# A change to a kernel

A Trainium2 kernel in raw Bass. Each change is traced through the code before it is run; then its result is given, and at the end why.

## The inputs

From the reference program:

~~~python
kernel_name = 'mk_gnn_ffn_d1_gnn_r8_0ffe34'
~~~

The reference program's inputs, by name, type and shape:

~~~text
x: float32 [6250, 256]
src: int32 [100000]
dst: int32 [100000]
L0_gnn_W: float32 [256, 256]
L0_gnn_att_src: float32 [8, 32]
L0_gnn_att_dst: float32 [8, 32]
L0_gnn_bias: float32 [256]
L0_gnn_ln_scale: float32 [256]
L0_gnn_ln_bias: float32 [256]
L0_ffn_W_gat: float32 [256, 16]
L0_ffn_att_src: float32 [4, 4]
L0_ffn_att_dst: float32 [4, 4]
L0_ffn_b_gat: float32 [16]
L0_ffn_ln_gamma: float32 [16]
L0_ffn_ln_beta: float32 [16]
L0_ffn_W1: float32 [4, 256, 512]
L0_ffn_b1: float32 [4, 512]
L0_ffn_W2: float32 [4, 512, 256]
L0_ffn_b2: float32 [4, 256]
L0_ffn_edge_index: int32 [2, 131072]
~~~

## The kernel

This version passes the check below. Parts that the changes do not touch are left out, as marked.

~~~python
import concourse.bass as bass
from concourse import mybir
from contextlib import ExitStack
N = 6250
T = 49
NP = T * 128
D = 256
BLK = 128
CH = 4
NSL = 4
CG = 8
HB = 512
# ... lines 13 to 19 stand in the diff
    def one(self):
        self.n += 1
        return self.sem, 1
    def now(self):
        return self.sem, self.n
class Graph:
    pass
def build(nc, x_d, src_d, dst_d, W_d, as_d, ad_d, bias_d, lns_d, lnb_d, Wg_d, gas_d, gad_d, bg_d, gam_d, bet_d,
# ... lines 28 to 32 left out
    X = mybir.AxisListType.X
    ctx = ExitStack()
    with ctx:
# ... lines 36 to 43 left out
        flags = sb("flags", [1, 16], i32)
# ... lines 45 to 67 left out
        J2, K2, NC2, W2 = g2.J, g2.K, g2.NCH, g2.W
        NG1 = NC1 // CG
        SECT = list(range(52, NC2 // W2, 2)) + [NC2 // W2]
        NSEC = len(SECT) - 1
# ... lines 72 to 77 left out
        Y_d = nc.dram_tensor("Y", (25, 4, 128, 2 * D), f32).ap()
        big = sb("big", [128, (T + 1) * g1.R])
        x_f = sb("x_sb", [128, T * D])
        x_sb = x_f[:, :].rearrange("p (t d) -> p t d", d=D)
        acc1 = big[:, :].rearrange("p (t r) -> p t r", r=g1.R)
        acc2f = sb("acc2", [128, (T + 1) * g2.AR])
        acc2 = acc2f[:, :].rearrange("p (t r) -> p t r", r=g2.AR)
        xT = acc1
        early = sb("early", [128, 4608])
# ... lines 87 to 96 left out
        gB = sb("gB", [128, 3, 16])
# ... lines 98 to 106 left out
        epsc = sb("epsc", [128, 1])
# ... lines 108 to 126 left out
        Gb = sb("Gb", [128, NSL, CH, g1.R])
# ... lines 128 to 181 left out
        W1s = early[:, 0:2048].rearrange("p (w k f) -> p w k f", w=2, k=2)
        W2s = early[:, 2048:4096].rearrange("p (w f d) -> p w f d", w=2, f=4)
        Gt2 = [z.rearrange("p (c r) -> p c r", r=g2.P) for z in (g1.dl[:, 0:512], g1.tab[:, 0:512], early[:, 4096:4608])]
        Mb = [z.bitcast(b16).rearrange("p (c w r) -> p c w r", w=3, c=W2) for z in (g1.tmf[:, 0:960], iota16[:, 128:1088])]
        S2 = Sall[:, 0:2048].bitcast(b16).rearrange("p (s c n) -> p s c n", s=2, c=W2)
# ... lines 187 to 192 left out
        z2 = [z.rearrange("p s c h -> p (s c h)")[:, 0:64].rearrange("p (c h) -> p c h", h=4) for z in (zb, zc)]
        hh = Gb[:, :, :, :].rearrange("p s c r -> p (s c r)")[:, 0:4096].rearrange("p (s f n) -> p s f n", s=2, f=4)
        Yb = [z.rearrange("p (t d) -> p t d", t=2)
              for z in (idx1f[:, 0:512], idx1f[:, 512:1024], idx1f[:, 1024:1536])]
# ... lines 197 to 204 stand in the diff
        s_c, s_v, s_stage, s_cnt, p_tot, s_pair, p_flag, s_flag, s_fold = sems(
            "s_c s_v s_stage s_cnt p_tot s_pair p_flag s_flag s_fold")
        a_rs, s_mv, s_nb, a_xn, p_tr, v_xT, a_xT, p_ft, a_hc, v_tw = sems("a_rs s_mv s_nb a_xn p_tr v_xT a_xT p_ft a_hc v_tw")
        s_pk, p_pk, s_map, p_map, s_ready, s_tab = sems("s_pk p_pk s_map p_map s_ready s_tab")
# ... lines 209 to 215 left out
        s_bF, v_mk, p_mk, s_dg, p_tot2, s_tm2, s_tails, s_base, p_ps, v_pk = sems(
            "s_bF v_mk p_mk s_dg p_tot2 s_tm2 s_tails s_base p_ps v_pk")
        s_lane, v_bv, a_av, p_pl, s_idx2 = sems("s_lane v_bv a_av p_pl s_idx2")
        l_x2 = sems("l_x2_0 l_x2_1 l_x2_2 l_x2_3 l_x2_4")
        s_xz, a_x1, v_f, a_eu, v_st, a_ln, v_l, s_raw = sems("s_xz a_x1 v_f a_eu v_st a_ln v_l s_raw")
        s_self, a_self, s_start2 = sems("s_self a_self s_start2")
        names2 = "v_st v_oh a_tw p_ad v_z a_ex v_ms p_sm v_wh v_ad"
        main2 = dict(zip(names2.split(), sems(" ".join(n + "2" for n in names2.split()))))
        tail2 = dict(zip(names2.split(), sems(" ".join(n + "z" for n in names2.split()))))
        main2["l_g"], tail2["l_g"] = sems("l_gg0 l_gg1 l_gg2"), sems("l_gz0 l_gz1 l_gz2")
        main2["l_dr"], tail2["l_dr"] = sems("l_dq0 l_dq1"), sems("l_dz0 l_dz1")
        p_d2, a_d2, l_d2 = sems("p_d2 a_d2 l_d2")
        l_w1, l_y = sems("l_w10 l_w11"), sems("l_y0 l_y1 l_y2")
# ... lines 229 to 234 stand in the diff
            for b in range(T):
                yield 500, [("cmask", b)]
            for n in range(4):
                yield 3000, [("offsets", n)]
# ... lines 239 to 253 left out
        for cost, step in sort_order():
            sort_steps.append(step)
# ... lines 256 to 259 left out
        for step, t in zip(sort_steps, due):
            sort_slots[min(t * FILL1 // spent, FILL1)].extend(step)
        MAPAT = next(n for n, ops in enumerate(sort_slots) if ("tails",) in ops) // CG + 3
        def sort_at(n):
            return sort_slots[n] if n < len(sort_slots) else []
        def ffn_order():
# ... lines 266 to 276 left out
            for bi in range(len(blk)):
                turns = ([up(bi + 1)] if bi + 1 < len(blk) else []) + [down(bi)]
                while turns:
                    for one in list(turns):
                        step = next(one, None)
                        if step is None:
                            turns.remove(one)
                        else:
                            yield step
# ... lines 286 to 294 stand in the diff
        for bi, (_, gi) in enumerate(blk):
            for j in range(groups[gi][1]):
                downs[(bi, j)] = len(downs)
        last_down = {bi: downs[(bi, groups[gi][1] - 1)] for bi, (_, gi) in enumerate(blk)}
        stores, slot_of = {}, {}
        ny = 0
        for (bi, j), n in downs.items():
# ... lines 302 to 314 left out
        def sp_ffn(sp, op):
            if op[0] == "weights":
                ei = op[1]
                s = ei % 2
                if ei >= 2:
                    sp.wait_ge(p_up, 4 * 13 * (ei - 1))
                else:
                    sp.wait_ge(s_tab, 2)
                    sp.wait_ge(a_hc, 2 * T)
                    sp.wait_ge(p_ft, 2 * T)
                    sp.wait_ge(l_h[0], 16 * 49)
                    sp.wait_ge(l_h[1], 16 * 49)
                sp.dma_start(W1s[:, s, :, :], W1_d[ei].rearrange("(k p) f -> p k f", p=128)).then_inc(l_w1[s], 16)
                if ei >= 2:
                    sp.wait_ge(p_dn, last_down[13 * (ei - 1) - 1] + 1)
                sp.dma_start(W2s[:, s, :, :], W2_d[ei].rearrange("(f p) d -> p f d", p=128)).then_inc(l_w1[s], 16)
            if op[0] == "down":
                _, bi, j = op
                n = downs[(bi, j)]
                if n in stores:
                    ei, gi = blk[bi]
                    t0, nt = groups[gi]
                    ti, k, sl = t0 + j, (1 if nt == 1 else 2), stores[n]
                    sp.wait_ge(v_y, n + 1)
                    sp.dma_start(Y_d[ti // 2, ei, :, 0:k * D], Yb[sl][:, 0:k, :].rearrange("p t d -> p (t d)")).then_inc(l_y[sl], 16)
# ... lines 340 to 345 left out
        def sp_edges2(sp, m, lo, hi, base, fill):
            nf = 0
            sp_rows2(sp, m, 2 * lo, base)
            sp_rows2(sp, m, 2 * lo + 1, base)
            for i in range(lo, hi + 2):
                for u in range(4):
                    if u in (1, 2) and i + 1 < hi:
                        sp_rows2(sp, m, 2 * i + 1 + u, base)
                    for k in range(CH):
                        if fill:
                            for op in ffn_at(nf):
                                sp_ffn(sp, op)
                            nf += 1
        def sync_program(sp):
# ... lines 360 to 364 left out
            for k in range(4):
                sp.dma_start(x_sb[:, 12 * k:12 * k + 12, :], xv[:, 12 * k:12 * k + 12, :]).then_inc(l_x, 16)
            sp.wait_ge(s_stage, 4)
            sp.dma_start(x_sb[0:N - 48 * 128, 48, :], x_d[48 * 128:N, :]).then_inc(l_x, 16)
            slow = dict(allow_slow_non_contiguous=True)
            sp.dma_start(Wt, W_d.rearrange("(k p) n -> p k n", p=128), **slow).then_inc(l_w, 16)
            sp.dma_start(Wx1[:, :, 0:D], W_d.rearrange("(k p) n -> p k n", p=128), **slow).then_inc(l_w, 16)
# ... lines 372 to 405 left out
            sp.free_register(reg)
# ... lines 407 to 421 left out
            for k in range(4):
                sp.dma_start(x_sb[:, 12 * k:12 * k + 12, :], xv[:, 12 * k:12 * k + 12, :]).then_inc(l_x2[k], 16)
            sp.wait_ge(s_xz, 1)
            sp.dma_start(x_sb[0:N - 48 * 128, 48, :], x_d[48 * 128:N, :]).then_inc(l_x2[4], 16)
# ... lines 426 to 432 left out
            sp_true_peaks(sp, g2, 3, 1 + 1)
            sp_ffn(sp, ("weights", 0))
            sp_ffn(sp, ("weights", 1))
            sp.wait_ge(l_d2, 32)
# ... lines 437 to 472 stand in the diff
            sp.wait_ge(l_o, 16 * 25)
        def sp_true_peaks(sp, q, flagged, ready):
            reg = sp.alloc_register(f"sp_peak{q.n}")
            sp.wait_ge(s_flag, flagged)
            sp.load([reg], flags[0:1, q.n:q.n + 1])
            with sp.If_ne(reg, 0):
                sp.wait_ge(s_ready, ready)
                sp.dma_start(q.asrc.rearrange("(t p) h -> p t h", p=128), asall[:, :, 0:q.H]).then_inc(l_ta[q.n - 1], 16)
            sp.free_register(reg)
        def g_true_peaks(g, q, flagged, ready):
            reg = g.alloc_register(f"g_peak{q.n}")
            rows = (big if q.n == 1 else early)[:, 0:q.NCH * q.H].rearrange("p (c h) -> p c h", h=q.H)
            g.wait_ge(s_flag, flagged)
            g.load([reg], flags[0:1, q.n:q.n + 1])
            with g.If_ne(reg, 0):
# ... lines 488 to 493 left out
            g.free_register(reg)
        def g_edges2(g, m, lo, hi, base):
            for i in range(lo, hi):
                s, r = i % 3, i - base
                if r >= 3:
                    g.wait_ge(m["v_ms"], 6 * (r - 2))
                for k in range(W2):
                    c = i * W2 + k
                    g.indirect_dma_start(out=Gt2[s][:, k, :], out_offset=None, in_=g2.table,
                                         in_offset=bass.IndirectOffsetOnAxis(ap=g2.idx[:, c:c + 1], axis=0)).then_inc(m["l_g"][s], 16)
        def pool_program(g):
# ... lines 505 to 509 left out
            g.memset(epsc[:, :], 1e-5).then_inc(s_c, 1)
            g.wait_ge(s_c, 4)
            for out, op in ((ident, ALU.is_equal), (tri, ALU.is_gt), (ident16, ALU.is_equal)):
                g.affine_select(out=out[:, :], in_=ones[:, :], compare_op=op, fill=0.0, base=0, pattern=[[1, 128]],
                                channel_multiplier=-1).then_inc(s_c, 1)
            g.affine_select(out=rmask[:, :], in_=ones[:, 0:1], compare_op=ALU.is_gt, fill=0.0, base=N - 48 * 128,
# ... lines 516 to 522 left out
            reg = g.alloc_register("g_flag0")
            g.wait_ge(s_flag, 1)
            g.load([reg], flags[0:1, 0:1])
            with g.If_ne(reg, 0):
# ... lines 527 to 533 left out
            g.free_register(reg)
# ... lines 535 to 543 left out
                    g.indirect_dma_start(out=G1[:, i % 2, k, :], out_offset=None, in_=g1.table,
                                         in_offset=bass.IndirectOffsetOnAxis(ap=g1.idx[:, c:c + 1], axis=0)).then_inc(l_g[i % 2], 16)
            g_true_peaks(g, g2, 3, 2)
            g.wait_ge(s_tab, 2)
# ... lines 548 to 561 stand in the diff
                if m >= 2:
                    a.wait_ge(p_tr, m - 1)
                a.activation(xn[:, i % 2, :], x_sb[:, i, :], ACT.Identity, scale=rs[:, i:i + 1], bias=nb[:, i:i + 1]).then_inc(a_xn, 1)
            if q is g2 and 0 <= i - 1 < T:
                m1 = m - 1
                a.wait_ge(p_tr, m1 + 1)
                a.copy(xT[:, i - 1, 0:256].rearrange("p (k n) -> p k n", k=2),
                       pbank[m1 % 2][:, 0:256].rearrange("p (k n) -> p k n", k=2)).then_inc(a_xT, 1)
# ... lines 570 to 575 left out
        def a_sort(a, op):
            if op[0] == "onehots":
# ... lines 578 to 583 left out
                a.activation(Ad[n], iota16[:, 0:128], ACT.Abs, scale=-1.0, bias=laneF[:, j:j + 1]).then_inc(a_av, 1)
                a.wait_ge(a_av, 2 * j + 1)
                a.activation(Av[n], Ad[n], ACT.Relu, scale=nuF[:, j:j + 1], bias=uF[:, j:j + 1]).then_inc(a_av, 1)
        def a_ffn(a, op):
            if op[0] == "up" and op[3] == 1:
                _, bi, f, _ = op
                ei, gi = blk[bi]
                n, nt, b = 4 * bi + f, groups[gi][1], 5 + (4 * bi + f) % 2
                a.wait_ge(p_up, n + 1)
                if bi >= 2:
                    a.wait_ge(p_dn, last_down[bi - 2] + 1)
                a.activation(hh[:, bi % 2, f, 0:nt * 128], pbank[b][:, 0:nt * 128], ACT.Gelu,
                             bias=b1c[:, ei, f:f + 1]).then_inc(a_gel, 1)
        def a_edges2(a, m, lo, hi, base, fill, tag):
            regs = [a.alloc_register(f"acr{tag}_{k}") for k in range(W2)]
            nf = 0
            def tables(i, u):
                r = i - base
                if u == 0:
                    a.load(regs, g2.tm[0:1, i * W2:i * W2 + W2])
                    if r >= 2:
                        a.wait_ge(m["p_ad"], 4 * (r - 2) + 4)
                for k in range(u * CH, u * CH + CH):
                    t = a.copy(tabw[:, i % 2, 24 * k:24 * k + 24],
                               tab3f[:, bass.ds(a.snap(regs[k], min_val=0, max_val=T * 24), 24)])
                t.then_inc(m["a_tw"], 1)
            for u in range(4):
                tables(lo, u)
            for i in range(lo, hi + 2):
                for u in range(4):
                    if u == 0 and lo <= i - 1 < hi:
                        r = i - 1 - base
                        a.wait_ge(m["v_z"], 4 * r + 4)
                        a.activation(Gt2[(i - 1) % 3][:, :, 16:20], z2[(i - 1) % 2], ACT.Exp).then_inc(m["a_ex"], 1)
                    if i + 1 < hi:
                        tables(i + 1, u)
                    for k in range(CH):
                        if fill:
                            for op in ffn_at(nf):
                                a_ffn(a, op)
                            nf += 1
            for r in regs:
                a.free_register(r)
        def scalar_program(a):
            a.wait_ge(s_c, 9)
            a.wait_ge(s_mv, 1)
            a.activation(rs1[:, 0:T], mv1[:, 0:T, 1], ACT.Sqrt, bias=epsc[:, :]).then_inc(a_rs, 1)
# ... lines 631 to 633 left out
            for i in range(NG1 + 1):
                if i >= 1:
                    e = i - 1
                    a.wait_ge(v_z, 4 * e + 4)
                    a.activation(G1[:, e % 2, :, 256:264], z1b[:, e % 2, :, :], ACT.Exp).then_inc(a_ex, 1)
# ... lines 639 to 646 left out
            for h, (kn, rows) in enumerate(((4, 128), (4, 128), (1, NC2 - 1024))):
# ... lines 648 to 650 left out
            for i in range(T + 2):
                if i < T:
                    a.wait_ge(l_x2[i // 12], 16)
                    if i >= 2:
                        a.wait_ge(v_f, 5 * (i - 2) + 3)
                    a.activation(xn[:, i % 2, :], x_sb[:, i, :], ACT.Identity, scale=rs1[:, i:i + 1],
                                 bias=nb1[:, i:i + 1]).then_inc(a_x1, 1)
                    a.wait_ge(v_f, v_f_at("u", i))
                    a.activation(fold[:, i % 2, :], acc1[:, i, 0:256], ACT.Exp).then_inc(a_eu, 1)
            a.wait_ge(s_mv, 2)
            a.activation(rs2[:, 0:T], mv2[:, 0:T, 1], ACT.Sqrt, bias=epsc[:, :]).then_inc(a_rs, 1)
            a.wait_ge(s_nb, 2)
            for i in range(T + BT + 3):
                if i < T:
                    u = acc1[:, i, 0:256]
                    a.activation(u, u, ACT.Identity, scale=rs2[:, i:i + 1], bias=nb2[:, i:i + 1]).then_inc(a_ln, 1)
                if 0 <= i - 1 < T and ((i - 1) % BT == BT - 1 or i == T):
# ... lines 668 to 670 left out
                    a.activation(rs3[:, lo:i], mv3[:, lo:i, 1], ACT.Sqrt, bias=epsc[:, :]).then_inc(a_rs, 1)
# ... lines 672 to 677 left out
            a.activation(acc2[:, 0:T, 16:20], small4[:, :].rearrange("p (t h) -> p t h", h=4), ACT.Exp).then_inc(a_self, 1)
            a.wait_ge(s_start2, 1)
            for step in ffn_steps[0:PRE2]:
                for op in step:
# ... lines 682 to 713 stand in the diff
        sc4 = late2[:, 784:980].rearrange("p (t c) -> p t c", t=T)
# ... lines 715 to 720 stand in the diff
                        [("st",  i - 2), None, ("ag", i - 2)] if 0 <= i - 2 < T else []]
                for k in range(3):
                    for r in rows:
# ... lines 724 to 733 left out
        def p_features(pe, q, Wx, i, m):
# ... lines 735 to 745 left out
            if 0 <= i - 1 < T:
                i1, m1 = i - 1, m - 1
                if q is g1:
                    pe.wait_ge(v_xT, m1 + 1)
                    if m1 == 0:
                        pe.wait_ge(s_fold, 1)
                else:
                    pe.wait_ge(a_xT, m1 + 1 - T)
                if m1 >= 2:
                    pe.wait_ge(v_tw, m1 - 1)
                col = xT[:, i1, 0:256].rearrange("p (k n) -> p k n", k=2) if q is g2 else xTb[:, i1 % 2, :, :]
                for k in range(2):
                    t = pe.matmul(pbank[2 + m1 % 2][:, 0:M], col[:, k, :], Wx[:, k, :], start=k == 0, stop=k == 1)
# ... lines 759 to 817 left out
        def p_ffn(pe, op):
            if op[0] == "up":
                _, bi, f, k = op
                ei, gi = blk[bi]
                t0, nt = groups[gi]
                n, w, b = 4 * bi + f, ei % 2, 5 + (4 * bi + f) % 2
                if k == 0:
                    if f == 0 and gi == 0:
                        pe.wait_ge(l_w1[w], 32 * (ei // 2 + 1))
                    if n >= 2:
                        pe.wait_ge(a_gel, n - 1)
                t = pe.matmul(pbank[b][:, 0:nt * 128], W1s[:, w, k, f * 128:f * 128 + 128],
                              xT[:, t0:t0 + nt, k * 128:k * 128 + 128], start=k == 0, stop=k == 1)
                if k == 1:
                    t.then_inc(p_up, 1)
            if op[0] == "down":
                _, bi, j = op
                ei, gi = blk[bi]
                n, w = downs[(bi, j)], ei % 2
                b = (4, 7)[n % 2]
                if n >= 2:
                    pe.wait_ge(v_y, n - 1)
                for f in range(4):
                    if j == 0:
                        pe.wait_ge(a_gel, 4 * bi + f + 1)
                    t = pe.matmul(pbank[b][:, 0:D], hh[:, bi % 2, f, j * 128:j * 128 + 128], W2s[:, w, f, :], start=f == 0, stop=f == 3)
                t.then_inc(p_dn, 1)
        def p_edges2(pe, m, lo, hi, base, fill):
            nf = 0
            def lookups(n):
                i, u = divmod(n, 4)
                r = i - base
                pe.wait_ge(m["a_tw"], n - 4 * base + 1)
                pe.wait_ge(m["v_st"], 2 * r + u // 2 + 1)
                if r >= 2:
                    pe.wait_ge(m["v_z"], 4 * (r - 2) + 1)
                for k in range(u * CH, u * CH + CH):
                    t = pe.matmul(pbank[i % 2][:, 24 * k:24 * k + 24], ST2[:, k // 8, k % 8, :], tabw[:, i % 2, 24 * k:24 * k + 24],
                                  start=True, stop=True)
                t.then_inc(m["p_ad"], 1)
            for i in range(lo, hi + 2):
                for u in range(4):
                    for k in range(CH):
                        c = (i - 2) * W2 + u * CH + k
                        if c >= lo * W2:
                            rc = c - base * W2
                            if u == 0 and k == 0:
                                pe.wait_ge(m["v_ms"], 6 * (i - 2 - base) + 6)
                            if k == 0:
                                pe.wait_ge(m["v_oh"], 4 * (i - 2 - base) + u + 1)
                            if rc >= 16 and rc % 8 == 0:
                                pe.wait_ge(m["v_wh"], rc // 8 - 1)
                            pe.matmul(pbank[2 + c // 8 % 2][:, c % 8 * 60:c % 8 * 60 + 60], S2[:, i % 2, u * CH + k, :],
                                      Mb[i % 2][:, u * CH + k, :, :], start=True, stop=True).then_inc(m["p_sm"], 1)
                        if k == 2 and u >= 2 and i < hi:
                            lookups(4 * i + 2 * u - 4)
                            lookups(4 * i + 2 * u - 3)
                        if fill:
                            for op in ffn_at(nf):
                                p_ffn(pe, op)
                            nf += 1
        def tensor_program(pe):
# ... lines 880 to 929 left out
            for r in regs:
                pe.free_register(r)
# ... lines 932 to 942 left out
            p_true_peaks(pe, g2, 3, 2)
            pe.wait_ge(s_tab, 2)
            pe.wait_ge(s_start2, 1)
# ... lines 946 to 963 stand in the diff
                v.tensor_scalar(nchi[:, :], in_, float(add), None, ALU.add).then_inc(*c.one())
                v.wait_ge(*c.now())
                v.tensor_scalar(nchi[:, :], nchi[:, :], 7, None, ALU.arith_shift_right).then_inc(*c.one())
# ... lines 967 to 975 left out
            def offsets(cum):
                v.tensor_tensor(off[:, :], cum, nch[:, :], ALU.subtract).then_inc(*c.one())
# ... lines 978 to 982 left out
            def tile_counts(q, made):
# ... lines 984 to 987 left out
                if q.n == 2:
                    v.tensor_scalar(t128[:, 0:q.K], pidx[:, 0:q.K], q.cum[:, T - 1:T], -float(T), ALU.is_ge, ALU.mult).then_inc(*c.one())
# ... lines 990 to 992 left out
                v.tensor_scalar(tci[:, 0, 0:q.K], tcn[:, 0:q.K], float(q.AR), None, ALU.mult).then_inc(*c.one())
                v.wait_ge(*c.now())
                v.tensor_scalar(tci[:, 1, 0:q.K], tcn[:, 0:q.K], float(2 * q.H), None, ALU.mult).then_inc(made, 1)
# ... lines 996 to 998 left out
            v.memset(x_sb[:, T - 1, :], 0.0).then_inc(s_stage, 1)
# ... lines 1000 to 1005 left out
            for b in range(T):
                v.tensor_scalar(sc1, bF1, float(b), 0.0, ALU.is_equal, ALU.add, accum_out=cnt[:, b:b + 1]).then_inc(*c.one())
                v.wait_ge(*c.now())
            v.scalar_tensor_tensor(sc1, dst1, 1.0, nxt1, ALU.mult, ALU.is_gt, accum_out=small[:, 0:1]).then_inc(s_cnt, 1)
# ... lines 1010 to 1016 left out
            v.tensor_tensor(dd[:, :], off[:, :], tot[:, :], ALU.subtract).then_inc(*c.one())
# ... lines 1018 to 1020 left out
            v.tensor_tensor(nch[:, :], nch[:, :], dd[:, :], ALU.subtract).then_inc(*c.one())
# ... lines 1022 to 1024 left out
            v.tensor_scalar(off[:, :], tot[:, :], 0.0, None, ALU.is_gt).then_inc(*c.one())
# ... lines 1026 to 1029 left out
            v.tensor_tensor(dd[:, :], dd[:, :], g1.cum[:, :], ALU.subtract).then_inc(*c.one())
# ... lines 1031 to 1033 left out
            v.tensor_tensor(off[:, 0:T - 1], dd[:, 1:T], dd[:, 0:T - 1], ALU.subtract).then_inc(*c.one())
# ... lines 1035 to 1042 left out
            v.tensor_scalar(pairu[:, 0:K1], pair[:, 0:K1], float(J1 - 1), 0.0, ALU.min, ALU.max).then_inc(*c.one())
# ... lines 1044 to 1046 left out
            v.tensor_copy(flags[0:1, 0:1], pbank[2][0:1, 0:1]).then_inc(s_flag, 1)
            v.wait_ge(l_w, 16 * 15)
            for w in range(2):
                v.tensor_tensor(fold, Wt, attB[:, w, :].unsqueeze(1).broadcast_to([128, 2, D]), ALU.mult).then_inc(*c.one())
# ... lines 1051 to 1066 left out
            for i in range(T):
                v.bn_stats(bst[:, i, :], x_sb[:, i, :]).then_inc(*c.one())
# ... lines 1069 to 1075 left out
            for i in range(T + 2):
                if 0 <= i - 1 < T:
                    m1 = i - 1
                    v.wait_ge(p_tr, m1 + 1)
                    if m1 >= 2:
                        v.wait_ge(p_ft, m1 - 1)
                    v.tensor_copy(xTb[:, m1 % 2, :, :], pbank[m1 % 2][:, 0:256].rearrange("p (k n) -> p k n", k=2)).then_inc(v_xT, 1)
# ... lines 1083 to 1160 left out
            def messages(e):
# ... lines 1162 to 1164 left out
                v.tensor_tensor(hv, hv, G1[:, s, :, 256:264].unsqueeze(3).broadcast_to([128, CG, 8, 32]), ALU.mult).then_inc(v_msg, 1)
# ... lines 1166 to 1190 left out
            v.memset(x_sb[:, T - 1, :], 0.0).then_inc(s_xz, 1)
# ... lines 1192 to 1196 left out
            for kind, i in fin:
                s = i % 2
                u = acc1[:, i, 0:256]
                if kind == "n":
                    uh = u.rearrange("p (h c) -> p h c", c=32)
                    v.tensor_tensor(uh, uh, rec[:, i, :].unsqueeze(2).broadcast_to([128, 8, 32]), ALU.mult).then_inc(v_f, 1)
# ... lines 1203 to 1225 left out
            for i in range(T + BT + 3):
# ... lines 1227 to 1231 left out
                for k in range(3):
                    for what, n in rows:
# ... lines 1234 to 1244 left out
                        if (what, k) == ("b", 2):
                            v.wait_ge(v_l, lnd[(n, 1)])
                            if n % 12 == 0:
                                v.wait_ge(l_x2[n // 12], 16)
                            v.tensor_tensor(x_sb[:, n, :], x_sb[:, n, :], u, ALU.add).then_inc(v_l, 1)
                            ln[0] += 1
                            lnd[(n, 2)] = ln[0]
                        if (what, k) == ("c", 0):
                            v.wait_ge(v_l, lnd[(n, 2)])
                            if n == T - 1:
                                v.tensor_scalar(x_sb[:, T - 1, :], x_sb[:, T - 1, :], rmask[:, :], None, ALU.mult).then_inc(v_l, 1)
                                ln[0] += 1
                                v.wait_ge(v_l, ln[0])
                            v.bn_stats(bst[:, n, :], x_sb[:, n, :]).then_inc(v_st, 1)
# ... lines 1259 to 1265 left out
                if i > BT:
                    m2 = i - BT - 3
                    if 0 <= m2 < T:
                        b = 2 + (T + m2) % 2
                        v.wait_ge(a_hc, T + m2 + 1)
                        v.tensor_copy(acc2[:, m2, 0:20], pbank[b][:, 0:20]).then_inc(*c.one())
                        v.tensor_copy(g2.tab[:, 8 * m2:8 * m2 + 4], pbank[b][:, 20:24]).then_inc(v_tw, 1)
            v.wait_ge(v_tw, 2 * T)
            v.tensor_copy(asall[:, :, 0:4], acc2[:, 0:T, 16:20]).then_inc(*c.one())
# ... lines 1275 to 1281 left out
            v.tensor_tensor(zo, acc2[:, 0:T, 16:20], tab2[:, :, 0:4], ALU.add).then_inc(*c.one())
# ... lines 1283 to 1285 left out
            v.tensor_tensor(zo, zo, tab2[:, :, 4:8], ALU.subtract).then_inc(s_self, 1)
            v.wait_ge(a_self, 1)
            for h in range(4):
                v.tensor_tensor(acc2[:, 0:T, 4 * h:4 * h + 4], acc2[:, 0:T, 4 * h:4 * h + 4],
                                acc2[:, 0:T, 16 + h:17 + h].broadcast_to([128, T, 4]), ALU.mult).then_inc(*c.one())
            v.wait_ge(*c.now())
            v.memset(acc2[:, T, :], 0.0).then_inc(s_start2, 1)
            for step in ffn_steps[0:PRE2]:
# ... lines 1294 to 1421 stand in the diff
            v.reciprocal(rs[:, lo:hi], rs[:, lo:hi]).then_inc(*c.one())
            v.wait_ge(*c.now())
            v.scalar_tensor_tensor(nb[:, lo:hi], mv[:, lo:hi, 0], -1.0, rs[:, lo:hi], ALU.mult, ALU.mult).then_inc(s_nb, 1)
        def v_unsorted(v, c, shift7, prefix, padded_chunks, offsets, tile_counts):
            reg = v.alloc_register("v_flag0")
            v.wait_ge(s_flag, 1)
            v.load([reg], flags[0:1, 0:1])
            kept, c.sem, c.n = (c.sem, c.n), s_xv, 0
            with v.If_ne(reg, 0):
# ... lines 1431 to 1440 left out
                onesJ = ones[:, 0:1].broadcast_to([128, J1])
                v.memset(posu, float(2 ** 26)).then_inc(*c.one())
                v.wait_ge(*c.now())
                for b in range(T):
                    v.tensor_scalar(masku, bF1, float(b), None, ALU.is_equal).then_inc(*c.one())
# ... lines 1446 to 1465 left out
        def shift_table(v, c, q, n):
# ... lines 1467 to 1469 left out
            v.tensor_reduce(small[:, 0:H], asall[:, :, 0:H].rearrange("p t h -> p h t"), X, ALU.max).then_inc(*c.one())
            v.tensor_reduce(small[:, H:2 * H], asall[:, :, 0:H].rearrange("p t h -> p h t"), X, ALU.min).then_inc(*c.one())
# ... lines 1472 to 1474 left out
            v.tensor_reduce(small[0:2 * H, 16:17], pbank[4][0:2 * H, 0:128], X, ALU.max).then_inc(*c.one())
# ... lines 1476 to 1482 left out
            v.tensor_reduce(small[0:1, 20:21], q.flagrow[:, 0:H], X, ALU.max).then_inc(*c.one())
            v.wait_ge(*c.now())
            v.tensor_scalar(flags[0:1, q.n:q.n + 1], small[0:1, 20:21], SPREAD, None, ALU.is_gt).then_inc(s_flag, 1)
            v.tensor_copy(tabv[:, :, H:2 * H], q.peak[:, 0:H].unsqueeze(1).broadcast_to([128, T, H])).then_inc(*c.one())
            v.memset(q.tab[:, T * 2 * H:(T + 1) * 2 * H], 0.0).then_inc(*c.one())
            v.wait_ge(*c.now())
        def finish_shift(v, c, q):
# ... lines 1490 to 1501 left out
            v.tensor_tensor(rest, whole, parts[0], ALU.subtract).then_inc(*c.one())
# ... lines 1503 to 1505 left out
            v.tensor_tensor(rest, rest, parts[1], ALU.subtract).then_inc(*c.one())
# ... lines 1507 to 1553 left out
        def v_sort(v, c, op, tile_counts):
# ... lines 1555 to 1705 left out
            if op[0] == "decode":
                w, step = op[1], op[2]
                R, E, M, L, A, Q = (t.bitcast(i32) for t in dcd)
# ... lines 1709 to 1759 left out
        def v_ffn(v, op):
            if op[0] == "down":
                _, bi, j = op
                ei = blk[bi][0]
                n = downs[(bi, j)]
                sl = slot_of[n] % NYB
                v.wait_ge(p_dn, n + 1)
                if slot_of[n] >= NYB:
                    v.wait_ge(l_y[sl], 16 * (slot_of[n] // NYB))
                v.tensor_tensor(Yb[sl][:, j % 2, :], pbank[(4, 7)[n % 2]][:, 0:D], b2B[:, ei, :], ALU.add).then_inc(v_y, 1)
        def v_edges2(v, m, lo, hi, base, fill, tag):
# ... lines 1771 to 1833 left out
                v.tensor_tensor(o, o, sums2[c // 8 % 2][:, c % 8, :], ALU.add).then_inc(m["v_ad"], 1)
# ... lines 1835 to 1895 left out
~~~

## The check

Each version is built for the chip and then run in the instruction-level simulator with its race detector on. The run must end, and the outputs must be finite and agree with the reference within bounds. A version can fail by a data race, a semaphore race, a deadlock, NaN or inf, wrong values, a read of memory that it has not written, or a refusal by the build. The simulator fills memory that was never written with NaN and refuses most reads of bytes that still belong to an earlier tile.

## Change 1, to the kernel above

~~~diff
--- before.py
+++ after.py
@@ -13,7 +13,6 @@
 HW = 576
 SPREAD = 16.0
 PRE2 = 24
-PACE = 645
 class Tick:
     def __init__(self, sem):
         self.sem, self.n = sem, 0
@@ -197,8 +196,13 @@
         NYB = len(Yb)
         groups = [(4 * i, 4) for i in range(12)] + [(48, 1)]
         blk = [(ei, gi) for ei in range(4) for gi in range(13)]
-        NY = 6
-        Yr = big[:, 0:NY * 2048].rearrange("p (s e t d) -> p s e t d", s=NY, e=4, t=2)
+        Yr = [z.rearrange("p (e t d) -> p e t d", e=4, t=2) for z in
+              [big[:, 2048 * n:2048 * n + 2048] for n in range(6)] +
+              [early[:, 2048 * n:2048 * n + 2048] for n in range(2)] +
+              [Gb[:, :, :, :].rearrange("p s c r -> p (s c r)")[:, 2048 * n:2048 * n + 2048] for n in range(2)]]
+        NY = len(Yr)
+        def outs(n):
+            return min(8 * n + 8, 4 * T)
         l_e1, l_e2, l_x, l_w, l_row, l_blk, l_tm1, l_tml1, l_tm2, l_tml2 = sems(
             "l_e1 l_e2 l_x l_w l_row l_blk l_tm1 l_tml1 l_tm2 l_tml2")
         l_h = sems("l_h0 l_h1")
@@ -229,6 +233,7 @@
         p_up, a_gel, p_dn, v_y = sems("p_up a_gel p_dn v_y")
         s_sc, a_sc, v_out, l_o = sems("s_sc a_sc v_out l_o")
         l_yr = sems("l_yr0 l_yr1 l_yr2 l_yr3 l_yr4 l_yr5")
+        l_y2 = l_yr + l_x2[0:4]
         DONE2 = SECT[0] * W2
         def sort_order():
             yield 2000, [("keys",)]
@@ -286,9 +291,9 @@
                 if blk[bi][1] == 12 and blk[bi][0] + 2 < 4:
                     yield [("weights", blk[bi][0] + 2)]
         ffn_steps = list(ffn_order())
-        NFILL2 = 4 * CH * (SECT[0] + 2)
-        taken = [PRE2 + n * PACE // 1000 for n in range(NFILL2 + 1)]
-        LATE = min(taken[-1], len(ffn_steps))
+        NFILL2 = 4 * CH * SECT[0]
+        taken = [PRE2 + n * (len(ffn_steps) - PRE2) // NFILL2 for n in range(NFILL2 + 1)]
+        taken += [len(ffn_steps)] * (2 * 4 * CH)
         def ffn_at(n):
             return [op for s in ffn_steps[taken[n]:taken[n + 1]] for op in s]
         downs = {}
@@ -437,36 +442,36 @@
             for step in ffn_steps[0:PRE2]:
                 for op in step:
                     sp_ffn(sp, op)
+            reg, rn = sp.alloc_register("sp_tail"), sp.alloc_register("sp_tailn")
+            sp.wait_ge(s_tails, NSEC)
+            sp.load([reg], flags[0:1, 4:5])
             sp_edges2(sp, main2, 0, SECT[0], 0, True)
-            reg = sp.alloc_register("sp_tail")
-            for n in range(NSEC):
-                sp.wait_ge(s_tails, NSEC)
-                sp.load([reg], flags[0:1, 4 + n:5 + n])
-                with sp.If_ne(reg, 0):
-                    sp.wait_ge(main2["v_ad"], DONE2)
-                    sp_edges2(sp, tail2, SECT[n], SECT[n + 1], SECT[0], False)
+            with sp.If_ne(reg, 0):
+                sp.wait_ge(main2["v_ad"], DONE2)
+                sp_edges2(sp, tail2, SECT[0], SECT[1], SECT[0], False)
+                for n in range(1, NSEC):
+                    sp.load([rn], flags[0:1, 4 + n:5 + n])
+                    with sp.If_ne(rn, 0):
+                        sp_edges2(sp, tail2, SECT[n], SECT[n + 1], SECT[0], False)
+            sp.free_register(rn)
             sp.free_register(reg)
-            for step in ffn_steps[LATE:]:
-                for op in step:
-                    sp_ffn(sp, op)
             sp.wait_ge(p_dn, len(downs))
             for k in range(NYB):
                 sp.wait_ge(l_y[k], y_end[k])
             def yload(n):
-                s, k = n % NY, (1 if n == 24 else 2)
+                k = 1 if n == 24 else 2
                 if n >= NY:
-                    sp.wait_ge(v_out, 8 * (n - NY) + 8)
-                sp.dma_start(Yr[:, s, :, 0:k, :].rearrange("p e t d -> p e (t d)"),
-                             Y_d[n, :, :, 0:k * D].rearrange("e p c -> p e c")).then_inc(l_yr[s], 16)
+                    sp.wait_ge(v_out, outs(n - NY))
+                sp.dma_start(Yr[n % NY][:, :, 0:k, :].rearrange("p e t d -> p e (t d)"),
+                             Y_d[n, :, :, 0:k * D].rearrange("e p c -> p e c")).then_inc(l_y2[n % NY], 16)
             for n in range(NY):
                 yload(n)
             for n in range(25):
+                sp.wait_ge(v_out, outs(n))
                 if n < 24:
-                    sp.wait_ge(v_out, 8 * n + 8)
                     sp.dma_start(out_d[n * 256:n * 256 + 256, :].rearrange("(t p) d -> p t d", p=128),
                                  x_sb[:, 2 * n:2 * n + 2, :]).then_inc(l_o, 16)
                 else:
-                    sp.wait_ge(v_out, 196)
                     sp.dma_start(out_d[48 * 128:N, :], x_sb[0:N - 48 * 128, 48, :]).then_inc(l_o, 16)
                 if n + NY < 25:
                     yload(n + NY)
@@ -548,14 +553,18 @@
             g.wait_ge(s_start2, 1)
             g.wait_ge(l_h[0], 16 * 49)
             g.wait_ge(l_h[1], 16 * 49)
+            reg, rn = g.alloc_register("g_tail"), g.alloc_register("g_tailn")
+            g.wait_ge(s_tails, NSEC)
+            g.load([reg], flags[0:1, 4:5])
             g_edges2(g, main2, 0, SECT[0], 0)
-            reg = g.alloc_register("g_tail")
-            for n in range(NSEC):
-                g.wait_ge(s_tails, NSEC)
-                g.load([reg], flags[0:1, 4 + n:5 + n])
-                with g.If_ne(reg, 0):
-                    g.wait_ge(main2["v_ad"], DONE2)
-                    g_edges2(g, tail2, SECT[n], SECT[n + 1], SECT[0])
+            with g.If_ne(reg, 0):
+                g.wait_ge(main2["v_ad"], DONE2)
+                g_edges2(g, tail2, SECT[0], SECT[1], SECT[0])
+                for n in range(1, NSEC):
+                    g.load([rn], flags[0:1, 4 + n:5 + n])
+                    with g.If_ne(rn, 0):
+                        g_edges2(g, tail2, SECT[n], SECT[n + 1], SECT[0])
+            g.free_register(rn)
             g.free_register(reg)
         def a_features(a, q, i, m, rs, nb):
             if i < T:
@@ -682,32 +691,26 @@
                     a_ffn(a, op)
             a.wait_ge(s_tab, 2)
             a.wait_ge(l_tml2, 16)
+            reg, rn = a.alloc_register("a_tail"), a.alloc_register("a_tailn")
+            a.wait_ge(s_tails, NSEC)
+            a.load([reg], flags[0:1, 4:5])
             a_edges2(a, main2, 0, SECT[0], 0, True, "b")
-            reg = a.alloc_register("a_tail")
-            for n in range(NSEC):
-                a.wait_ge(s_tails, NSEC)
-                a.load([reg], flags[0:1, 4 + n:5 + n])
-                with a.If_ne(reg, 0):
-                    a.wait_ge(main2["v_ad"], DONE2)
-                    a_edges2(a, tail2, SECT[n], SECT[n + 1], SECT[0], False, f"z{n}")
+            with a.If_ne(reg, 0):
+                a.wait_ge(main2["v_ad"], DONE2)
+                a_edges2(a, tail2, SECT[0], SECT[1], SECT[0], False, "z0")
+                for n in range(1, NSEC):
+                    a.load([rn], flags[0:1, 4 + n:5 + n])
+                    with a.If_ne(rn, 0):
+                        a_edges2(a, tail2, SECT[n], SECT[n + 1], SECT[0], False, f"z{n}")
+            a.free_register(rn)
             a.free_register(reg)
-            at = LATE
-            for n in range(1, LATE_OPS + 1):
-                if n == LATE_SQRT:
-                    a.wait_ge(s_sc, 1)
-                    a.activation(late_ct, late_ct, ACT.Sqrt, scale=1.0 / 16, bias=epsc[:, :]).then_inc(a_sc, 1)
-                if n == LATE_EXP:
-                    a.wait_ge(s_sc, 2)
-                    a.activation(late_r1, late_r1, ACT.Exp).then_inc(a_sc, 1)
-                for step in ffn_steps[at:at + 2]:
-                    for op in step:
-                        a_ffn(a, op)
-                at += 2
-            for step in ffn_steps[at:]:
-                for op in step:
-                    a_ffn(a, op)
+            a.wait_ge(s_sc, 1)
+            a.activation(sq, hk, ACT.Square).then_inc(a_sc, 1)
+            a.wait_ge(s_sc, 2)
+            a.activation(late_ct, late_ct, ACT.Sqrt, scale=1.0 / 16, bias=epsc[:, :]).then_inc(a_sc, 1)
+            a.wait_ge(s_sc, 3)
+            a.activation(late_r1, late_r1, ACT.Exp).then_inc(a_sc, 1)
         BT = 7
-        LATE_OPS, LATE_SQRT, LATE_EXP = 50, 12, 47
         late2 = Sall
         hk = late2[:, 1472:2256].rearrange("p (t c) -> p t c", t=T)
         sq = late2[:, 0:784].rearrange("p (t c) -> p t c", t=T)
@@ -715,6 +718,9 @@
         late_r1 = late2[:, 980:1176].rearrange("p (t c) -> p t c", t=T)
         gate = late2[:, 1176:1372].rearrange("p (t c) -> p t c", t=T)
         late_m1, late_ct = late2[:, 1372:1421], late2[:, 1421:1470]
+        rank = late2[:, 2256:2452].rearrange("p (t c) -> p t c", t=T)
+        over = [late2[:, 2452 + 196 * n:2648 + 196 * n].rearrange("p (t c) -> p t c", t=T)[:, :, 0:3 - n] for n in range(3)]
+        bmean = late2[:, 3040:3044]
         def fin_order():
             for i in range(T + 2):
                 rows = [[("n", i), ("b", i), ("u", i)] if i < T else [], [("e", i - 1), ("s", i - 1)] if 0 <= i - 1 < T else [],
@@ -946,18 +952,19 @@
             for step in ffn_steps[0:PRE2]:
                 for op in step:
                     p_ffn(pe, op)
+            reg, rn = pe.alloc_register("p_tail"), pe.alloc_register("p_tailn")
+            pe.wait_ge(s_tails, NSEC)
+            pe.load([reg], flags[0:1, 4:5])
             p_edges2(pe, main2, 0, SECT[0], 0, True)
-            reg = pe.alloc_register("p_tail")
-            for n in range(NSEC):
-                pe.wait_ge(s_tails, NSEC)
-                pe.load([reg], flags[0:1, 4 + n:5 + n])
-                with pe.If_ne(reg, 0):
-                    pe.wait_ge(main2["v_ad"], DONE2)
-                    p_edges2(pe, tail2, SECT[n], SECT[n + 1], SECT[0], False)
+            with pe.If_ne(reg, 0):
+                pe.wait_ge(main2["v_ad"], DONE2)
+                p_edges2(pe, tail2, SECT[0], SECT[1], SECT[0], False)
+                for n in range(1, NSEC):
+                    pe.load([rn], flags[0:1, 4 + n:5 + n])
+                    with pe.If_ne(rn, 0):
+                        p_edges2(pe, tail2, SECT[n], SECT[n + 1], SECT[0], False)
+            pe.free_register(rn)
             pe.free_register(reg)
-            for step in ffn_steps[LATE:]:
-                for op in step:
-                    p_ffn(pe, op)
         def vector_program(v):
             c = Tick(s_v)
             def shift7(out, in_, add):
@@ -1294,128 +1301,92 @@
                 for op in step:
                     v_ffn(v, op)
             v.wait_ge(s_start2, 1)
+            reg, rn = v.alloc_register("v_tail"), v.alloc_register("v_tailn")
+            v.wait_ge(s_tails, NSEC)
+            v.load([reg], flags[0:1, 4:5])
             v_edges2(v, main2, 0, SECT[0], 0, True, "b")
-            reg = v.alloc_register("v_tail")
-            for n in range(NSEC):
-                v.wait_ge(s_tails, NSEC)
-                v.load([reg], flags[0:1, 4 + n:5 + n])
-                with v.If_ne(reg, 0):
-                    v.wait_ge(main2["v_ad"], DONE2)
-                    v_edges2(v, tail2, SECT[n], SECT[n + 1], SECT[0], False, f"z{n}")
-                    v.wait_ge(tail2["v_ad"], (SECT[n + 1] - SECT[0]) * W2)
+            with v.If_ne(reg, 0):
+                v.wait_ge(main2["v_ad"], DONE2)
+                for n in range(NSEC):
+                    def section():
+                        v_edges2(v, tail2, SECT[n], SECT[n + 1], SECT[0], False, f"z{n}")
+                        v.wait_ge(tail2["v_ad"], (SECT[n + 1] - SECT[0]) * W2)
+                    if n == 0:
+                        section()
+                    else:
+                        v.load([rn], flags[0:1, 4 + n:5 + n])
+                        with v.If_ne(rn, 0):
+                            section()
+            v.free_register(rn)
             v.free_register(reg)
             v.wait_ge(main2["v_ad"], DONE2)
-            at = [LATE, 0]
-            def more():
-                for step in ffn_steps[at[0]:at[0] + 2]:
-                    for op in step:
-                        v_ffn(v, op)
-                at[0] += 2
-                at[1] += 1
             def bc16(ap):
                 return ap.unsqueeze(1).broadcast_to([128, T, 16])
             def col(ap, n):
                 return ap.unsqueeze(2).broadcast_to([128, T, n])
+            def heads(ap):
+                return ap.rearrange("p t (h c) -> p t h c", c=4)
             r1, m1, ct = late_r1, late_m1, late_ct
             v.tensor_scalar(r1, acc2[:, 0:T, 16:20], 1e-16, None, ALU.add).then_inc(*c.one())
-            more()
+            for i in range(4):
+                v.memset(rank[:, :, i], float(3 - i)).then_inc(*c.one())
+            v.tensor_reduce(bmean, gB[:, 2, :].rearrange("p (h c) -> p c h", c=4), X, ALU.add).then_inc(*c.one())
             v.wait_ge(*c.now())
             v.reciprocal(r1, r1).then_inc(*c.one())
-            more()
-            v.wait_ge(*c.now())
-            for h in range(4):
-                v.tensor_tensor(hk[:, :, 4 * h:4 * h + 4], acc2[:, 0:T, 4 * h:4 * h + 4],
-                                r1[:, :, h:h + 1].broadcast_to([128, T, 4]), ALU.mult).then_inc(*c.one())
-                more()
+            v.tensor_scalar(bmean, bmean, 0.25, None, ALU.mult).then_inc(*c.one())
+            v.wait_ge(*c.now())
+            v.tensor_tensor(heads(hk), heads(acc2[:, 0:T, 0:16]), r1.unsqueeze(3).broadcast_to([128, T, 4, 4]), ALU.mult).then_inc(*c.one())
             v.wait_ge(*c.now())
             v.tensor_tensor(hk, hk, bc16(gB[:, 0, :]), ALU.add).then_inc(*c.one())
-            more()
             v.wait_ge(*c.now())
             v.tensor_reduce(m1, hk, X, ALU.add).then_inc(*c.one())
-            more()
             v.wait_ge(*c.now())
             v.tensor_scalar(m1, m1, 1.0 / 16, None, ALU.mult).then_inc(*c.one())
-            more()
-            v.wait_ge(*c.now())
-            v.tensor_tensor(hk, hk, col(m1, 16), ALU.subtract).then_inc(*c.one())
-            more()
-            v.wait_ge(*c.now())
-            v.tensor_tensor(sq, hk, hk, ALU.mult).then_inc(*c.one())
-            more()
-            v.wait_ge(*c.now())
+            v.wait_ge(*c.now())
+            v.tensor_tensor(hk, hk, col(m1, 16), ALU.subtract).then_inc(s_sc, 1)
+            v.wait_ge(s_sc, 1)
+            hg = big[:, 2048 * 6:2048 * 6 + T * 16].rearrange("p (t c) -> p t c", t=T)
+            v.wait_ge(p_dn, len(downs))
+            v.tensor_tensor(hg, hk, bc16(gB[:, 1, :]), ALU.mult).then_inc(*c.one())
+            v.wait_ge(a_sc, 1)
             v.tensor_reduce(ct, sq, X, ALU.add).then_inc(s_sc, 1)
-            more()
-            v.wait_ge(a_sc, 1)
+            v.wait_ge(*c.now())
+            v.tensor_reduce(sc4, hg.rearrange("p t (h c) -> p t c h", c=4), X, ALU.add).then_inc(*c.one())
+            v.wait_ge(a_sc, 2)
             v.reciprocal(ct, ct).then_inc(*c.one())
-            more()
-            v.wait_ge(*c.now())
-            v.tensor_tensor(hk, hk, col(ct, 16), ALU.mult).then_inc(*c.one())
-            more()
-            v.wait_ge(*c.now())
-            v.tensor_tensor(hk, hk, bc16(gB[:, 1, :]), ALU.mult).then_inc(*c.one())
-            more()
-            v.wait_ge(*c.now())
-            v.tensor_tensor(hk, hk, bc16(gB[:, 2, :]), ALU.add).then_inc(*c.one())
-            more()
-            v.wait_ge(*c.now())
-            v.tensor_tensor(sc4, hk[:, :, 0:4], hk[:, :, 4:8], ALU.add).then_inc(*c.one())
-            more()
-            v.wait_ge(*c.now())
-            v.tensor_tensor(sc4, sc4, hk[:, :, 8:12], ALU.add).then_inc(*c.one())
-            more()
-            v.wait_ge(*c.now())
-            v.tensor_tensor(sc4, sc4, hk[:, :, 12:16], ALU.add).then_inc(*c.one())
-            more()
-            v.wait_ge(*c.now())
-            v.tensor_scalar(sc4, sc4, 0.25, None, ALU.mult).then_inc(*c.one())
-            more()
+            v.wait_ge(*c.now())
+            v.scalar_tensor_tensor(sc4, sc4, 0.25, col(ct, 4), ALU.mult, ALU.mult).then_inc(*c.one())
+            v.wait_ge(*c.now())
+            v.tensor_tensor(sc4, sc4, bmean.unsqueeze(1).broadcast_to([128, T, 4]), ALU.add).then_inc(*c.one())
             v.wait_ge(*c.now())
             v.tensor_reduce(m1, sc4, X, ALU.max).then_inc(*c.one())
-            more()
-            rank = sq[:, :, 0:4]
-            v.memset(rank, 0.0).then_inc(*c.one())
-            more()
-            v.wait_ge(*c.now())
-            for i in range(4):
-                for j in range(4):
-                    if i == j:
-                        continue
-                    op = ALU.is_ge if j < i else ALU.is_gt
-                    v.tensor_tensor(ct, sc4[:, :, j], sc4[:, :, i], op).then_inc(*c.one())
-                    more()
-                    v.wait_ge(*c.now())
-                    v.tensor_tensor(sq[:, :, i], sq[:, :, i], ct, ALU.add).then_inc(*c.one())
-                    more()
-                    v.wait_ge(*c.now())
-            v.tensor_scalar(rank, rank, 2.0, None, ALU.is_lt).then_inc(*c.one())
-            more()
             v.wait_ge(*c.now())
             v.tensor_tensor(r1, sc4, col(m1, 4), ALU.subtract).then_inc(s_sc, 1)
-            more()
-            v.wait_ge(a_sc, 2)
-            v.tensor_tensor(r1, r1, rank, ALU.mult).then_inc(*c.one())
-            more()
+            for n in range(3):
+                v.tensor_tensor(over[n], sc4[:, :, 0:3 - n], sc4[:, :, n + 1:4], ALU.is_ge).then_inc(*c.one())
+            v.wait_ge(*c.now())
+            for n in range(3):
+                v.tensor_tensor(rank[:, :, 0:3 - n], rank[:, :, 0:3 - n], over[n], ALU.subtract).then_inc(*c.one())
+                v.wait_ge(*c.now())
+                v.tensor_tensor(rank[:, :, n + 1:4], rank[:, :, n + 1:4], over[n], ALU.add).then_inc(*c.one())
+                v.wait_ge(*c.now())
+            v.wait_ge(a_sc, 3)
+            v.scalar_tensor_tensor(r1, rank, 2.0, r1, ALU.is_lt, ALU.mult).then_inc(*c.one())
             v.wait_ge(*c.now())
             v.tensor_reduce(ct, r1, X, ALU.add).then_inc(*c.one())
-            more()
             v.wait_ge(*c.now())
             v.reciprocal(ct, ct).then_inc(*c.one())
-            more()
             v.wait_ge(*c.now())
             v.tensor_tensor(gate, r1, col(ct, 4), ALU.mult).then_inc(*c.one())
-            for step in ffn_steps[at[0]:]:
-                for op in step:
-                    v_ffn(v, op)
             v.wait_ge(*c.now())
             for n in range(25):
-                s = n % NY
-                v.wait_ge(l_yr[s], 16 * (n // NY + 1))
-                for j in range(1 if n == 24 else 2):
-                    ti = 2 * n + j
-                    for ei in range(4):
+                tiles = range(2 * n, min(2 * n + 2, T))
+                v.wait_ge(l_y2[n % NY], 16 * (n // NY + 1 + (1 if n % NY >= 6 else 0)))
+                for ei in range(4):
+                    for j, ti in enumerate(tiles):
                         if ei:
-                            v.wait_ge(v_out, 4 * ti + ei)
-                        v.scalar_tensor_tensor(x_sb[:, ti, :], Yr[:, s, ei, j, :], gate[:, ti, ei:ei + 1], x_sb[:, ti, :],
+                            v.wait_ge(v_out, 8 * n + len(tiles) * (ei - 1) + j + 1)
+                        v.scalar_tensor_tensor(x_sb[:, ti, :], Yr[n % NY][:, ei, j, :], gate[:, ti, ei:ei + 1], x_sb[:, ti, :],
                                                ALU.mult, ALU.add).then_inc(v_out, 1)
         def rstd(v, c, mv, rs, nb, lo, hi, n):
             v.wait_ge(a_rs, n)
~~~

### Trace

1. Hunks in order.
- `PACE` is deleted.
- `Yr` becomes ten separate 2048-column views: six in `big`, two in `early`, two in `Gb`. `outs(n)` is added.
- `l_y2 = l_yr + l_x2[0:4]` reuses four old semaphores.
- `NFILL2` and `taken` now spread every FFN step from `PRE2` on over trips below `SECT[0]`; `LATE` goes.
- SP, Pool, ACT, PE and DVE load the tail flag before the main edges and nest sections 1 onward under section 0.
- The SP `yload` and output loop move to ten slots.
- ACT's late part becomes Square, Sqrt, Exp over `sq`, `late_ct`, `late_r1`.
- New views in `Sall`: `rank`, `over`, `bmean`. New view in `big`: `hg`.
- DVE's gate arithmetic is rewritten, and the combine loop is reordered with `ei` outside `j`.

2. FFN schedule. The length of `taken` is NFILL2+1+32, and NFILL2 = 16·52 = 832. The fill loop runs `range(lo, hi + 2)`, 54 trips of 16, so nf goes 0..863 and the highest index used is `taken[864]`; the list ends at index 864. At nf=0 the slice is 24 to 24 plus at most the ratio. At nf=831 it ends at `len(ffn_steps)`. From 832 on it is empty. SP, ACT and PE print this same count; the old constant `4 * CH * (SECT[0] + 2)` gives 864 too, so DVE's unprinted loop should match. All steps are therefore issued, and the deleted late loops leave nothing behind.

3. Could denser filling deadlock? Each engine runs a step at the same nf, before or after its edge work of that trip. SP's store waits `v_y` of the step DVE runs at that nf; DVE's `l_y` wait refers to a store three slots earlier. ACT's Gelu waits `p_up`, and PE's later steps wait `a_gel`. All these point to the same or an earlier step. The FFN's banks are 4 to 7, against 0 to 3 for lookups and sums, so no bank is newly shared. DVE's interleaving inside a trip is left out; nothing printed turns backward.

4. Tail flags. `wait_ge(s_tails, NSEC)` now stands before `main2`. `("tails",)` belongs to the sort steps, which are placed in the first layer's slots, so the increments precede this point. `flags` has 16 columns and 4+n stays inside for the sections used. Nesting gives the same result if a later section is never flagged when section 0 is not. `SECT` starts are ascending and a section is occupied when the chunk count passes its start; the flag's own formula is left out. Inside, `main2["v_ad"]` is still waited once by each engine before section 0, and that wait covers the later sections. `reg` stays live through the main loop, two registers beside ACT's 16; before, one lived beside 16 in the tail.

5. `Yr` bytes. `big` has 50·R columns, and `G1[..., 256:264]` requires R ≥ 264, so at least 13200. Slots 0 to 5 end at 12288. `early` slots cover 0:4096, exactly `W1s` and `W2s`; `Gt2[2]` begins at 4096. `Gb` slots cover 0:4096, exactly `hh`; `Gb` has at least 16·264 = 4224. Before any load SP executes `sp.wait_ge(p_dn, len(downs))`. Every down matmul follows its `a_gel`, which follows `p_up`, and PE completes matmuls in program order, as the Trainium skill states for TensorE. So reads of `xT`, `W1s`, `W2s`, `hh` and Gelu's writes are over. `Y_d` is settled by the `y_end` waits, kept unchanged.

6. Semaphore reuse: can an old increment satisfy the new wait? `l_x2[0..3]` each took one DMA of 16. A slot 6 load brings it to 32, and DVE waits 16·(0+1+1)=32 for n=6; for n=16, 16·3=48. Slot 0 at n=0,10,20 waits 16, 32, 48 on `l_yr`. The old waits at 16 by ACT and DVE come before their `a_gel` and `v_y`, hence before `p_dn` reaches its total and before the new DMA. A reload is issued only after `outs(n - NY)`, which lies after DVE's wait for the previous load. No two loads on one semaphore are in flight.

7. Combine counts. For n=0, `tiles` has two entries: ei=1, j=0 waits 8·0+2·0+0+1=1; j=1 waits 2. For n=12, ei=3, j=1 waits 96+4+2=102, the position of ei=2, j=1. For n=24 one tile: ei=3 waits 192+2+1=195. `outs(24)`=196 is the last. The output DMA of n waits `outs(n)`, so both rows are finished.

8. `hg` at 12288:13072 fits under 13200 and touches no `Yr` slot. It overlaps `xT` rows of tiles 46 to 48, but `v.wait_ge(p_dn, len(downs))` precedes it; DVE has issued all its `v_ffn` work by then, so that wait ends.

9. `Sall` views: `rank` 2256:2452, `over` 2452:3040, `bmean` to 3044. The declaration of `Sall` is left out; old `hk` already reaches 2256, and the total cannot be formed. Does PE still read `S2` there at the first write? `v.wait_ge(main2["v_ad"], DONE2)` stands before it, and the last `v_ad` follows the last sums, issued after every lookup. Closed. `rank` is filled by four memsets before any read; each `over[n]` is written before use.

10. ACT and DVE handshakes. `hk` subtract makes s_sc=1; ACT writes `sq`, a_sc=1, while DVE's `hg` only reads `hk`. Reduce of `sq` makes s_sc=2; Sqrt makes a_sc=2; DVE then takes the reciprocal. `r1` makes s_sc=3; Exp makes a_sc=3, waited before the masked product. `c.now()` before the scaling covers both the `sc4` reduce and the reciprocal; the one before the reduce covers `hg`. Same-engine reads all have a semaphore, as the Trainium skill's VectorE page demands.

11. Arithmetic. Mean over heads of hk·ct·g+b equals 0.25·ct·Σ(hk·g) plus `bmean`; the `"p t (h c) -> p t c h"` reduce sums heads. `rank` starts at 3−i, loses one for each later score not above it, and gains one for each earlier score at least equal: the old tie rule. Column 0, n=2 uses 0:1 against 3:4. The mask `is_lt` 2 keeps two. Shapes use three free dims at most, like the message multiply's `[128, CG, 8, 32]`, and each operand is SBUF.

12. Forecast: no fault stands. The riskiest new access is loading `Yr` over `Gb` and `early`, closed by `sp.wait_ge(p_dn, len(downs))`. What remains uncertain is the unprinted width of `Sall` and DVE's unprinted fill loop. The version should pass.

Verdict before the run: it passes the check (chance of passing: 84 in 100).

### Result

The version passed the check. It also gave the right result on a Trainium2 chip.

## Why change 1 passed

A near version failed with a data race:

~~~text
RaceCondition: Single-core race (core 0)
WRITE(big) without proper synchronization with prior op WRITE(big) that updates l_yr0 to 16, but this WRITE only waited on l_yr0 >= 0. The prior op is SDMA packets on HWDGE queue of SP (qSPDynamicHW) engines 0,1,2,3,4,5,6,7,8,9,10,11,12,13,14,15 (#486 on engine 0).
Prior Instruction I-1144 :  SP DMACopy wait:S[l_y2]>=528 out=[dt.float32@big_set:[[13200, 128], [512, 4], [1, 512]]] in=[dt.float32@Y_set:[[512, 128], [65536, 4], [1, 512]]] queue=qSPDynamicHW mode=Copy oob_is_err=True cce_op=AluOpType.bypass single_packet=False ant_dge_precooked=True  update:S[l_yr0]+=16
[cut]
~~~

From that version to this one:

~~~diff
--- before.py
+++ after.py
@@ -1346,5 +1346,5 @@
             v.tensor_tensor(hk, hk, col(m1, 16), ALU.subtract).then_inc(s_sc, 1)
             v.wait_ge(s_sc, 1)
-            hg = big[:, 0:T * 16].rearrange("p (t c) -> p t c", t=T)
+            hg = big[:, 2048 * 6:2048 * 6 + T * 16].rearrange("p (t c) -> p t c", t=T)
             v.wait_ge(p_dn, len(downs))
             v.tensor_tensor(hg, hk, bc16(gB[:, 1, :]), ALU.mult).then_inc(*c.one())
~~~

The easiest place to break was the scratch `hg`, which DVE writes into `big` while SP is already loading expert outputs there. SP issues `yload(n)` for the first ten slots once `p_dn` and the `l_y` waits are met; DVE waits on `s_sc` and `p_dn`, and on no `l_yr` semaphore, before writing `hg`. Nothing orders the two, so only disjoint bytes keep them safe. The six `big` slots of `Yr` fill columns 0 to 12287. `hg` starts at 2048 * 6 = 12288 and takes 49 * 16 = 784 columns, ending at 13072, inside the 13200 that the message prints as the row of `big`.

The near version put `hg` at `big[:, 0:T * 16]`, inside slot 0. Its message names the SP DMACopy into `big` that updates `l_yr0`, and a later write that had waited `l_yr0` only to 0. The message cuts off the second instruction; it is likely the `hg` multiply, since the offset of `hg` is the only line that differs. The rule, from the message: a write over a DMA's destination must be synchronized with that DMA, as by a wait on its semaphore or on a signal that follows such a wait. The DMA skill page agrees that the full count is what shows the data has landed.

The trace in hindsight. The forecast was right, and step 8 decided it: `hg` "touches no `Yr` slot". Its range 12288 to 13072 recounts correctly. Step 12 instead named the `Gb` and `early` loads as riskiest, though step 8 holds the access that broke in the near version.
Step 8 also holds in "overlaps `xT` rows of tiles 46 to 48": with R = 13200 / 50 = 264, column 12288 falls in row 46 at offset 144, and 13072 falls in row 49, so it spans rows 46 to 49; row 49 is the spare one and belongs to no tile, and the `p_dn` wait covers PE's reads of rows 46 to 48.
Steps 2, 3, 4 and 9 rested partly on left-out lines: DVE's fill loop, the flag formula, the width of `Sall`. The pass settles these doubts for the simulator, on these inputs.

To carry over. When scratch is placed in a buffer that DMA loads are refilling and both sides start from the same semaphore, add up the column ranges: without a wait that orders one side after the other, only disjoint bytes prevent a race.
